# A change to a kernel

A Trainium2 kernel in raw Bass. Each change is traced through the code before it is run; then its result is given, and at the end why.

## The inputs

From the reference program:

~~~python
kernel_name = 'mk_adaln_ffn_d1_seqx_r8_fa4d2c'
_drawn_inputs = setup_inputs
def setup_inputs(seed: int=0):
    np.random.seed(seed)
    _w = jnp.asarray
    def _rec_inputs():
        import jax
        import jax.numpy as jnp
        _rk = jax.random.key(seed)
        x = -0.000125 + 0.9999 * jax.random.normal(jax.random.fold_in(_rk, 1), (128, 32, 512), jnp.float32)
        _lenS = 32 - jax.random.randint(jax.random.fold_in(_rk, 7), (128,), 0, max(1, 32 // 4) + 1, jnp.int32)
        _lenS2 = 32 - jax.random.randint(jax.random.fold_in(_rk, 8), (128,), 0, max(1, 32 // 4) + 1, jnp.int32)
        cond_128 = 0.0061147 + 1.02565 * jax.random.normal(jax.random.fold_in(_rk, 11), (128, 128), jnp.float32)
        fside_S_0 = -0.022604 + 0.987366 * jax.random.normal(jax.random.fold_in(_rk, 12), (32,), jnp.float32)
        return (x, cond_128, fside_S_0)
    x, cond_128, fside_S_0 = _rec_inputs()
    def _L0_cond_setup():
        import jax, jax.numpy as jnp
        import numpy as np
        from jax import lax
        N, C_IN, L = (32, 32, 512)
        C_OUT, K, GROUPS = (32, 9, 4)
        C_DIM, PAD, STRIDE = (128, 4, 1)
        key = jax.random.key(seed)
        k1, k2, k3, k4, k5 = jax.random.split(key, 5)
        x = jax.random.normal(k1, (N, C_IN, L), dtype=jnp.float32)
        c = jax.random.normal(k2, (N, C_DIM), dtype=jnp.float32)
        weight = jax.random.normal(k3, (C_OUT, C_IN // GROUPS, K), dtype=jnp.float32)
        c_weight = jax.random.normal(k4, (C_OUT, C_DIM), dtype=jnp.float32)
        bias = jax.random.normal(k5, (C_OUT,), dtype=jnp.float32)
        return {'x': x, 'c': c, 'weight': weight, 'c_weight': c_weight, 'bias': bias}
    _L0_cond_all = _L0_cond_setup()
    _L0_cond_in = {k: v for k, v in _L0_cond_all.items() if k in ('weight', 'c_weight')}
    del _L0_cond_all
    def _L0_ffn_setup():
        import jax, jax.numpy as jnp
        import numpy as np
        D = 512
        F = 1376
        B, S = (4, 256)
        key = jax.random.key(seed)
        k_x, k_g, k_u, k_d = jax.random.split(key, 4)
        scale = 0.02
        return {'x': jax.random.normal(k_x, (B, S, D), dtype=jnp.float32), 'W_gate': jax.random.normal(k_g, (F, D), dtype=jnp.float32) * scale, 'W_up': jax.random.normal(k_u, (F, D), dtype=jnp.float32) * scale, 'W_down': jax.random.normal(k_d, (D, F), dtype=jnp.float32) * scale}
    _L0_ffn_all = _L0_ffn_setup()
    _L0_ffn_in = {k: v for k, v in _L0_ffn_all.items() if k in ('W_gate', 'W_up', 'W_down')}
    del _L0_ffn_all
    return {'x': x, 'cond_128': cond_128, 'fside_S_0': fside_S_0, 'L0_cond_weight': _L0_cond_in['weight'], 'L0_cond_c_weight': _L0_cond_in['c_weight'], 'L0_ffn_W_gate': _L0_ffn_in['W_gate'], 'L0_ffn_W_up': _L0_ffn_in['W_up'], 'L0_ffn_W_down': _L0_ffn_in['W_down']}
def setup_inputs(seed=0):
    import zlib
    import numpy as np
    out = dict(_drawn_inputs(seed))
    spreads = {}
    factors = {}
    for name, (base, spread) in spreads.items():
        noise = np.random.default_rng([zlib.crc32(name.encode()), seed]).standard_normal(out[name].shape)
        drawn = base * np.exp(spread * noise) if base else spread * noise
        out[name] = jnp.asarray(drawn.astype(out[name].dtype))
    for name, factor in factors.items():
        out[name] = (out[name] * factor).astype(out[name].dtype)
    return out
~~~

## The kernel

This version passes the check below. Parts that the changes do not touch are left out, as marked.

~~~python
from contextlib import ExitStack
import concourse.bass as bass
from concourse import mybir
F32 = mybir.dt.float32
F32R = mybir.dt.float32r
BF16 = mybir.dt.bfloat16
ALU = mybir.AluOpType
ACT = mybir.ActivationFunctionType
P = 128
def adaln_ffn(nc, x, cond, bias, conv_w, ctx_w, w_gate, w_up, w_down, out):
    N, CH, L = x.shape
    _, CG, TAPS = conv_w.shape
    F = w_gate.shape[0]
    G = CH // CG
    PAD = TAPS // 2
    R = P // CG
    KC = L // P
    JJ = P // R
    WB = 4
    STEPS = L // R // WB
    TOK = WB * P
    OB = TOK // N
    FC = -(-F // P)
    HEAD_P = R - PAD
    HEAD0 = HEAD_P * CG
    HALO = TAPS - 1
    QN = HALO + R
    TB0 = (R - HALO) * CG
    ROW = L + PAD
    assert N == P and CG == 8 and R == 16 and KC == 4 and QN % 2 == 0 and CH * CG * TAPS == conv_w.shape[0] * conv_w.shape[1] * conv_w.shape[2]
    def width(fc):
        return min(P, F - fc * P)
    GATE, UP, DOWN = range(3)
    EC = 6
    E = 2 * EC
    PER_STEP = (1, 1, 1, 1, 1, 1, 1, 1)
    NPERM = 3
    PERM_AHEAD = 2
    NLATE = 4
    NDOWN = 2
    assert EC >= 3
    def late_before_up(f):
        return ([(DOWN, 0)] if f == 0 else []) + ([(GATE, f + 2)] if EC <= f + 2 < FC else [])
    def late_after_up(f):
        return ([(UP, f + 2)] if EC <= f + 2 < FC else []) + ([(DOWN, f + 1)] if f + 1 < FC else [])
# ... lines 46 to 48 left out
    UNITS = len(units)
    number = {unit: n for n, unit in enumerate(units)}
    def gu(v):
        return (v % 2, v // 2)
    def permuter(v):
        return "POOL" if v >= E and v % 2 == 1 else "ACT"
    def permuted(v):
        return sum(permuter(w) == permuter(v) for w in range(v + 1))
    def early_at(k):
        first = sum(PER_STEP[:k])
        return range(min(first, E), min(first + PER_STEP[k], E) if k < STEPS else E)
    with ExitStack() as ctx:
        def sb(name, shape, dt=F32, stack=ctx):
            return stack.enter_context(nc.sbuf_tensor(name, shape, dt))
        def ps(name, shape):
            return ctx.enter_context(nc.psum_tensor(name, shape, F32))
        def sem(name):
            return ctx.enter_context(nc.semaphore(name))
# ... lines 67 to 74 left out
        h_hi = sb("h_hi", [P, KC, TOK], F32R)
        h_lo = sb("h_lo", [P, KC, TOK], F32R)
        g_hi = sb("g_hi", [P, 2, TOK], F32R)
        g_lo = sb("g_lo", [P, 2, TOK], F32R)
        stage = sb("stage", [P, 2, KC, TOK])
        with ExitStack() as late:
            w_late = sb("w_late", [P, NLATE, ROW], F32, late)
            perm_late = sb("perm_late", [P, NPERM, L], F32, late)
            down_nat = sb("down_nat", [P, NDOWN, KC, P], F32, late)
        xt_hi = sb("xt_hi", [P, (2 * WB + 1) * P], F32R)
        xt_lo = sb("xt_lo", [P, (2 * WB + 1) * P], F32R)
        x_in = sb("x_in", [P, CG, P])
        x_blk = sb("x_blk", [P, WB, R, CG])
        win = sb("win", [P, JJ, P])
        head = sb("head", [P, P])
        act_f = sb("act_f", [P, TOK])
        res = sb("res", [P, OB, L])
        ctxb = sb("ctxb", [P, G, P])
        toep = sb("toep", [P, G, QN, CG])
        ta_hi = sb("ta_hi", [P, P], F32R)
        ta_lo = sb("ta_lo", [P, P], F32R)
        tb_hi = sb("tb_hi", [P, P], F32R)
        tb_lo = sb("tb_lo", [P, P], F32R)
        ident = sb("ident", [P, P])
        ctx_w_rep = res[:, 0, :].rearrange("d (g p o) -> d g p o", g=G, p=R)
        cond_nat = res[:, 1, 0:P]
        cond_t = res[:, 1, P:2 * P]
        ctx_w_nat = res[0:CH, 1, 256:384]
        conv_w_t = res[0:CG * TAPS, 1, 384:384 + 3 * CH // 2].bitcast(BF16).rearrange("k (a o) -> k a o", a=3)
        conv_w_nat = res[0:CH, 1, 432:432 + CG * TAPS]
        conv_w_rest = res[0:CG * TAPS, 2, 160:160 + 2 * CH].rearrange("k (a o) -> k a o", a=2)
        SEL_W = QN + R - 1
        select = res[0:CG * TAPS, 2, 0:CG * SEL_W // 2].bitcast(BF16).rearrange("k (s c) -> k s c", c=CG)
        bias_nat = res[0:1, 2, 320:320 + CH]
        ones = res[0:1, 2, 352:352 + P]
        bias_rep = res[0:1, 3, :].rearrange("d (g p o) -> d g p o", g=G, p=R)
        acc = ps("acc", [P, OB, L])
        gate_ps = ps("gate_ps", [P, TOK])
        up_ps = ps("up_ps", [P, TOK])
        xt_ps = ps("xt_ps", [P, WB * P])
        conv_ps = ps("conv_ps", [P, WB * P])
        small_in = sem("small_in")
        consts = sem("consts")
        setup_t = sem("setup_t")
        parts = sem("parts")
        setup_c = sem("setup_c")
        setup_mm = sem("setup_mm")
        setup_done = sem("setup_done")
        w_loaded = [sem(f"w_loaded{i}") for i in range(E)]
        late_loaded = [sem(f"late_loaded{i}") for i in range(NLATE)]
        down_loaded = [sem(f"down_loaded{i}") for i in range(NDOWN)]
        w_wrapped = sem("w_wrapped")
        w_permuted = {e: sem(f"w_permuted_{e}") for e in ("ACT", "POOL")}
        w_turned = sem("w_turned")
# ... lines 129 to 134 left out
        x_blocked = sem("x_blocked")
# ... lines 136 to 140 left out
        conv_done = sem("conv_done")
        conv_out = sem("conv_out")
        staged = [[sem(f"staged{half}_{i}") for i in range(KC)] for half in range(2)]
# ... lines 144 to 157 left out
        def weight_views(u, wgu, wd):
            kind, fc = units[u]
            w = width(fc)
            if u < E:
                bank = acc[:, u % OB, :]
            else:
                bank = (xt_ps, conv_ps)[(u - E) % 2][:]
            if kind == DOWN:
                return wd[0:w, fc, :], bank[0:w, :]
            return wgu[:, :, kind, fc * P:fc * P + w], bank.rearrange("p (i f) -> p i f", f=P)[:, :, 0:w]
        CPG = STEPS + 1
        LD = 16
        def split3(hi_w, lo_w, hi_x, lo_x):
            return ((hi_w, hi_x), (lo_w, hi_x), (hi_w, lo_x))
        def x_place(grp, i):
            return x_first[:, i - 1] if isinstance(grp, int) and i > 0 else x_in[:]
        def load_x(eng, grp, i):
            eng.dma_start(x_place(grp, i), x[:, bass.ds(grp * CG, CG), i * P:(i + 1) * P]
                          ).then_inc(x_first_loaded[i] if isinstance(grp, int) else x_loaded, LD)
        def blocks(grp, k):
            if isinstance(grp, int) and k % 2 == 1:
                return act_f[:].rearrange("n (b r c) -> n b r c", b=WB, r=R)
            return x_blk
        def copy_block(copy, grp, k):
            r0 = (k % 2) * WB * R
            copy(blocks(grp, k)[:, :, :, :], x_place(grp, k // 2)[:, :, r0:r0 + WB * R]
                 .rearrange("n c (b r) -> n b r c", r=R)).then_inc(x_blocked, 1)
        def w_nat(v):
            return w_early[:, v, :] if v < E else w_late[:, (v - E) % NLATE, :]
        def w_perm(v):
            return perm_early[:, v % NPERM, :] if v < E else perm_late[:, (v - E) % NPERM, :]
        def permute_w(eng, copy, v):
            w = width(v // 2)
            eng.wait_ge(w_wrapped, v + 1)
            if v >= E + NPERM or NPERM <= v < E:
                eng.wait_ge(w_turned, number[gu(v - NPERM)] + 1)
            elif v >= E:
                eng.wait_ge(conv_done, CPG)
            copy(w_perm(v)[0:w].rearrange("f (i p j) -> f i p j", i=KC, p=R),
                 w_nat(v)[0:w, PAD:ROW].rearrange("f (i j p) -> f i p j", i=KC, p=R)
                 ).then_inc(w_permuted[permuter(v)], 1)
        def load_w(eng, v):
            kind, fc = gu(v)
            w = width(fc)
            if v >= E + NLATE:
                eng.wait_ge(w_turned, number[gu(v - NLATE)] + 1)
            elif v == E:
                eng.wait_ge(conv_done, CPG)
            done = w_loaded[v] if v < E else late_loaded[(v - E) % NLATE]
            eng.dma_start(w_nat(v)[0:w, 0:L], (w_gate, w_up)[kind][fc * P:fc * P + w, :]).then_inc(done, LD)
        def windows(grp, i):
            if isinstance(grp, int) and i in (1, 2):
                return res[:, 2 * i - 2:2 * i, :].rearrange("p a (w n) -> p (a w) n", n=P)
            return win
        block = ctx.enter_context(nc.Block())
        @block.sync
        def _(sp):
            def stage_chunk(grp, i):
                sp.wait_ge(conv_out, CPG * grp + 2 * i + 3)
                for o in range(CG):
                    sp.dma_start(stage[:, o // OB, i, (o % OB) * P:(o % OB + 1) * P],
                                 windows(grp, i)[o:P:CG, :, :]).then_inc(staged[o // OB][i], LD)
            def load_res(blk):
                for tt in range(OB):
                    sp.dma_start(res[:, tt, :], x[:, bass.ds(blk * OB + tt, 1), :]).then_inc(res_loaded[tt], LD)
            def store_y(blk, last=False):
                for tt in range(OB):
                    sp.wait_ge(acc_free, OB * blk + tt + 1)
                    sp.dma_start(out[:, bass.ds(blk * OB + tt, 1), :], res[:, tt, :]).then_inc(y_stored[tt], LD)
                for tt in range(OB):
                    sp.wait_ge(y_stored[tt], LD * (blk + 1))
                if not last:
                    load_res(blk + 1)
            def load_down(fc):
                w = width(fc)
                if fc >= NDOWN:
                    sp.wait_ge(w_turned, number[DOWN, fc - NDOWN] + 1)
                sp.dma_start(down_nat[:, fc % NDOWN, :, 0:w], w_down[:, fc * P:fc * P + w].rearrange("(q d) f -> d q f", d=P)
                             ).then_inc(down_loaded[fc % NDOWN], LD)
            sp.dma_start(conv_w_nat, conv_w.rearrange("o c k -> o (c k)")).then_inc(small_in, LD)
            sp.dma_start(ctx_w_nat, ctx_w).then_inc(small_in, LD)
            sp.dma_start(cond_nat, cond).then_inc(small_in, LD)
            sp.dma_start(bias_nat, bias.rearrange("(a o) -> a o", a=1)).then_inc(small_in, LD)
            load_x(sp, 0, 0)
            for i in range(1, KC):
                load_w(sp, 2 * i - 2)
                load_w(sp, 2 * i - 1)
                load_x(sp, 0, i)
            for v in range(2 * KC - 2, E):
                load_w(sp, v)
            for i in range(KC):
                stage_chunk(0, i)
            for v in range(E, E + NLATE):
                load_w(sp, v)
            for half in range(2):
                sp.wait_ge(staged[half][KC - 1], LD * OB)
            for fc in range(NDOWN):
                load_down(fc)
            for i in (1, 2):
                for half in range(2):
                    sp.wait_ge(staged[half][i], LD * OB)
            load_res(0)
            for kind, fc in units[E:]:
                if kind == DOWN and fc >= NDOWN:
                    load_down(fc)
                elif kind != DOWN and 2 * fc + kind >= E + NLATE:
                    load_w(sp, 2 * fc + kind)
            sp.wait_ge(w_turned, UNITS)
            def iteration(g, conv):
                if conv:
                    sp.wait_ge(x_blocked, STEPS * (g + 1))
                    load_x(sp, g + 1, 0)
                store_y(2 * g)
                if conv:
                    for i in range(KC):
                        if i < KC - 1:
                            sp.wait_ge(x_blocked, STEPS * (g + 1) + 2 * i + 2)
                            load_x(sp, g + 1, i + 1)
                        if i == 0:
                            sp.wait_ge(h_lo_done, 2 * KC * (g + 1))
                        stage_chunk(g + 1, i)
                store_y(2 * g + 1, last=not conv)
# ... lines 280 to 283 left out
        def _(pool):
            pool.memset(ident[:], 0.0).then_inc(consts, 1)
            pool.memset(res[0:CG * TAPS, 2, 0:CG * SEL_W // 2], 0.0).then_inc(consts, 1)
            pool.memset(ones, 1.0).then_inc(consts, 1)
            pool.memset(tb_hi[:, 0:TB0].bitcast(F32), 0.0).then_inc(consts, 1)
            pool.memset(tb_lo[:, 0:TB0].bitcast(F32), 0.0).then_inc(consts, 1)
            pool.wait_ge(consts, 5)
            pool.affine_select(out=ident[:], in_=ident[:], compare_op=ALU.not_equal, fill=1.0, base=0,
                               pattern=[[-1, P]], channel_multiplier=1).then_inc(consts, 1)
            sel = select[:, R - 1:R - 1 + TAPS, :]
            pool.affine_select(out=sel, in_=sel, compare_op=ALU.not_equal, fill=1.0, base=0,
                               pattern=[[-1, TAPS], [-TAPS, CG]], channel_multiplier=1).then_inc(consts, 1)
            def block_x(grp, k):
                if isinstance(grp, int):
                    pool.wait_ge(x_first_loaded[k // 2], LD)
                elif k % 2 == 0:
                    pool.wait_ge(x_loaded, LD * (KC * (grp - 1) + k // 2 + 1))
                if not isinstance(grp, int):
                    pool.wait_ge(x_turned, STEPS * grp + k)
                elif k == 1:
                    pool.wait_ge(x_blocked, 1)
                else:
                    pool.wait_ge(x_turned, k - 1)
                pool.sem_inc(blocking, 1)
                copy_block(pool.tensor_copy, grp, k)
            def wrap_w(v):
                if v < E:
                    pool.wait_ge(w_loaded[v], LD)
                else:
                    pool.wait_ge(late_loaded[(v - E) % NLATE], LD * ((v - E) // NLATE + 1))
                w = width(v // 2)
                pool.tensor_copy(w_nat(v)[0:w, L:ROW], w_nat(v)[0:w, 0:PAD]).then_inc(w_wrapped, 1)
            for v in range(PERM_AHEAD):
                wrap_w(v)
            for k in range(STEPS + 1):
                if k < STEPS - 1:
                    block_x(0, k + 1)
                for u in early_at(k):
                    if u + PERM_AHEAD < E:
                        wrap_w(u + PERM_AHEAD)
            for v in range(E, 2 * FC):
                wrap_w(v)
                if permuter(v) == "POOL":
                    permute_w(pool, pool.tensor_copy, v)
            with pool.Fori(0, G - 1) as g:
                for k in range(STEPS):
                    block_x(g + 1, k)
        @block.tensor
        def _(pe):
            def setup_transposes():
                pe.wait_ge(consts, 7)
                pe.wait_ge(small_in, 4 * LD)
                pe.transpose(xt_ps[0:CG * TAPS, 0:CH], conv_w_nat, ident[0:CH, 0:CH])
                pe.transpose(xt_ps[:, P:P + CH], ctx_w_nat, ident[0:CH, 0:CH])
                pe.transpose(xt_ps[:, 2 * P:3 * P], cond_nat, ident[:]).then_inc(setup_t, 1)
            def setup_products():
                pe.wait_ge(setup_c, 1)
                for q in range(QN):
                    bank, at = (gate_ps, up_ps)[q // (QN // 2)], (q % (QN // 2)) * CH
                    first = QN - 1 - q
                    for n in range(3):
                        mm = pe.matmul(bank[:, at:at + CH], select[:, first:first + R, :], conv_w_t[:, n, :],
                                       start=n == 0, stop=n == 2)
                mm.then_inc(setup_mm, 1)
                for g in range(G):
                    pe.matmul(conv_ps[:, g * P:(g + 1) * P], ctx_w_rep[:, g, :, :], cond_t, start=True, stop=False)
                    mm = pe.matmul(conv_ps[:, g * P:(g + 1) * P], bias_rep[:, g, :, :], ones, start=False, stop=True)
                mm.then_inc(setup_mm, 1)
            def turn_x(grp, k):
                pe.wait_ge(x_blocked, STEPS * grp + k + 1)
                if isinstance(grp, int) and k == 0:
                    pe.wait_ge(setup_c, 1)
                else:
                    pe.wait_ge(xt_lo_done, STEPS * grp + k)
                for b in range(WB):
                    mm = pe.transpose(xt_ps[:, b * P:(b + 1) * P], blocks(grp, k)[:, b, :, :], ident[:])
                mm.then_inc(x_turned, 1)
            def conv_head(grp):
                pe.wait_ge(t_lo_done, grp + 1)
                pe.wait_ge(xt_lo_done, STEPS * grp + 1)
                if isinstance(grp, int):
                    pe.wait_ge(setup_done, 2)
                else:
                    pe.wait_ge(conv_out, CPG * grp)
                passes = split3(tb_hi, tb_lo, xt_hi, xt_lo)
                for n, (t, v) in enumerate(passes):
                    mm = pe.matmul(conv_ps[:, 0:P], t[:], v[:, 0:P], start=n == 0, stop=n == 2)
                mm.then_inc(conv_done, 1)
            def conv_step(grp, k):
                pe.wait_ge(conv_out, CPG * grp + k + 1)
                at = (k % 2) * WB * P
                for n, (t, v) in enumerate(split3(ta_hi, ta_lo, xt_hi, xt_lo)):
                    pe.matmul(conv_ps[:], t[:], v[:, at:at + WB * P], start=n == 0, stop=False)
                cols = (WB if k < STEPS - 1 else WB - 1) * P
                for n, (t, v) in enumerate(split3(tb_hi, tb_lo, xt_hi, xt_lo)):
# ... lines 379 to 382 left out
                    mm = pe.matmul(conv_ps[:, 0:cols], t[:], v[:, at + P:at + P + cols], start=False, stop=n == 2)
                mm.then_inc(conv_done, 1)
            def turn_w(u):
                kind, fc = units[u]
# ... lines 387 to 392 left out
                elif u == E + 1:
                    pe.wait_ge(conv_out, CPG)
                elif u >= OB:
                    pe.wait_ge(w_lo_done, u - OB + 1)
                if kind == DOWN:
                    pe.wait_ge(down_loaded[fc % NDOWN], LD * (fc // NDOWN + 1))
                    for dq in range(KC):
                        mm = pe.transpose(bank[:, dq * P:(dq + 1) * P], down_nat[:, fc % NDOWN, dq, 0:w], ident[:])
                else:
                    v = 2 * fc + kind
                    pe.wait_ge(w_permuted[permuter(v)], permuted(v))
                    for i in range(KC):
                        mm = pe.transpose(bank[:, i, :], w_perm(v)[0:w, i * P:(i + 1) * P], ident[0:w, 0:w])
                mm.then_inc(w_turned, 1)
            def product(bank, which, f, chunks=range(KC), fresh_at=None, last_read=False, new_w=False):
                w = width(f)
                if new_w:
                    pe.wait_ge(w_lo_done, number[which, f] + 1)
                for i in chunks:
# ... lines 412 to 416 left out
                    if last_read and i < KC - 1:
                        mm.then_inc(h_read, 1)
                return mm
            def down(t, blk, half, f, new_w=False):
                pe.wait_ge(g_lo_done, t + 1)
                if new_w:
                    pe.wait_ge(w_lo_done, number[DOWN, f] + 1)
                w = width(f)
                for tt in range(OB):
                    if f == 0 and not new_w:
                        pe.wait_ge(acc_free, OB * blk - OB + tt + 1)
                    at = slice(tt * P, (tt + 1) * P)
                    for n, (gs, wt) in enumerate(((g_hi, wd_hi), (g_hi, wd_lo), (g_lo, wd_hi))):
                        mm = pe.matmul(acc[:, tt, :], gs[0:w, (half * FC + f) % 2, at], wt[0:w, f, :], start=f == 0 and n == 0, stop=f == FC - 1 and n == 2)
                    if f == FC - 1 and tt < OB - 1:
                        mm.then_inc(y_done, 1)
                mm.then_inc(g_read, 1)
            setup_transposes()
            turn_x(0, 0)
            setup_products()
            for k in range(STEPS):
                if k < STEPS - 1:
                    turn_x(0, k + 1)
                for u in early_at(k):
                    turn_w(u)
                if k == 0:
# ... lines 443 to 447 left out
            product(up_ps, UP, 0, range(KC - 1), new_w=True)
            product(gate_ps, GATE, 0, [KC - 1], fresh_at=0).then_inc(gate_done, 1)
            product(up_ps, UP, 0, [KC - 1]).then_inc(up_done, 1)
            def ffn_block(g, half, conv, new_w=False):
                blk = 2 * g + half
                for f in range(FC):
# ... lines 454 to 467 left out
                    if more:
                        pe.wait_ge(g_done, t + 1)
                        product(up_ps, UP, nf, last_read=nf == FC - 1, new_w=new_w and nf > 0).then_inc(up_done, 1)
                    if new_w:
                        for unit in late_after_up(f):
# ... lines 473 to 483 left out
        @block.scalar
        def _(act):
            def hi(dst, src):
                return act.activation(dst, src, ACT.Copy)
            def split_toep(grp):
                if isinstance(grp, int):
                    act.wait_ge(setup_done, 1)
                else:
                    act.wait_ge(conv_done, CPG * grp)
                hi(ta_hi[:], toep[:, bass.ds(grp, 1), HALO:QN, :])
                hi(tb_hi[:, TB0:P], toep[:, bass.ds(grp, 1), 0:HALO, :]).then_inc(t_hi_done, 1)
            def split_x(grp, k):
                if k >= 2:
                    act.wait_ge(conv_done, CPG * grp + k)
                elif not isinstance(grp, int):
                    act.wait_ge(conv_done, CPG * grp)
                act.wait_ge(x_turned, STEPS * grp + k + 1)
                at = (k % 2) * WB * P
                last = hi(xt_hi[:, at:at + WB * P], xt_ps[:])
                if k % 2 == 0 and k > 0:
                    last = hi(xt_hi[:, 2 * WB * P:], xt_ps[:, 0:P])
                last.then_inc(xt_hi_done, 1)
            def split_w(u):
                act.wait_ge(w_turned, u + 1)
                dst, src = weight_views(u, wgu_hi, wd_hi)
                hi(dst, src).then_inc(w_hi_done, 1)
            def split_h(grp, half, first=False):
                blk = 2 * grp + half
                for i in range(KC):
                    act.wait_ge(staged[half][i], LD * OB * (grp + 1))
                    if first:
                        pass
                    elif i < KC - 1:
                        act.wait_ge(h_read, (KC - 1) * (blk - 1) + i + 1)
                    else:
                        act.wait_ge(up_done, FC * blk)
                    hi(h_hi[:, i, :], stage[:, half, i, :]).then_inc(h_hi_done, 1)
            def sigmoid(s, f, first=False):
                act.wait_ge(gate_done, s + 1)
                if not first:
                    act.wait_ge(g_lo_done, s)
                w = width(f)
                act.activation(act_f[0:w, :], gate_ps[0:w, :], ACT.Sigmoid).then_inc(sig_done, 1)
            def split_g(s, f, slot, unused=False):
                act.wait_ge(g_done, s + 1)
                if not unused:
                    act.wait_ge(g_read, s - 1)
                w = width(f)
                hi(g_hi[0:w, slot, :], act_f[0:w, :]).then_inc(g_hi_done, 1)
            def weights(u):
                if u + PERM_AHEAD < E:
                    permute_w(act, hi, u + PERM_AHEAD)
                split_w(u)
            act.wait_ge(consts, 7)
            act.activation(head[0:1, 0:1], ones[0:1, 0:1], ACT.Sigmoid)
            act.wait_ge(x_first_loaded[0], LD)
            copy_block(hi, 0, 0)
            split_x(0, 0)
            for v in range(PERM_AHEAD):
                permute_w(act, hi, v)
            split_toep(0)
            for k in range(STEPS):
# ... lines 546 to 553 left out
            split_g(0, 0, 0, unused=True)
            def ffn_block(g, half, conv, new_w=False):
                for f in range(FC):
                    s, nf = (2 * g + half) * FC + f + 1, (f + 1) % FC
# ... lines 558 to 577 left out
            with act.Fori(0, G - 1) as g:
                ffn_block(g, 1, True)
                ffn_block(g + 1, 0, True)
            ffn_block(G - 1, 1, False)
        @block.vector
        def _(dve):
            def lo(dst, src, hi_part):
                return dve.tensor_tensor(dst, src, hi_part.bitcast(F32), ALU.subtract)
            def turn_small():
                dve.wait_ge(setup_t, 1)
                for n in range(3):
                    rest = xt_ps[0:CG * TAPS, 0:CH] if n == 0 else conv_w_rest[:, n - 1, :]
                    dve.tensor_copy(conv_w_t[:, n, :], rest).then_inc(parts, 1)
                    if n < 2:
                        dve.wait_ge(parts, 2 * n + 1)
                        dve.tensor_tensor(conv_w_rest[:, n, :], rest, conv_w_t[:, n, :], ALU.subtract).then_inc(parts, 1)
                        dve.wait_ge(parts, 2 * n + 2)
                dve.tensor_copy(cond_t, xt_ps[:, 2 * P:3 * P])
                dve.tensor_copy(ctx_w_rep, xt_ps[:, P:P + CH].rearrange("d (g a o) -> d g a o", g=G, a=1)
                                .broadcast_to([P, G, R, CG]))
                dve.wait_ge(small_in, 4 * LD)
                dve.tensor_copy(bias_rep, bias_nat.rearrange("d (g a o) -> d g a o", g=G, a=1)
                                .broadcast_to([1, G, R, CG])).then_inc(setup_c, 1)
            def read_toep():
                dve.wait_ge(setup_mm, 1)
                for n, bank in enumerate((gate_ps, up_ps)):
                    q0 = n * (QN // 2)
                    last = dve.tensor_copy(toep[:, :, q0:q0 + QN // 2, :],
                                           bank[:, 0:QN // 2 * CH].rearrange("p (q g o) -> p g q o", g=G, o=CG))
                last.then_inc(setup_done, 1)
            def read_ctx():
                dve.wait_ge(setup_mm, 2)
                dve.tensor_copy(ctxb[:].rearrange("p g n -> p (g n)"), conv_ps[:]).then_inc(setup_done, 1)
            def split_toep(grp):
                if isinstance(grp, int):
                    dve.wait_ge(setup_done, 1)
                dve.wait_ge(t_hi_done, grp + 1)
                lo(ta_lo[:].rearrange("p (q o) -> p q o", o=CG), toep[:, bass.ds(grp, 1), HALO:QN, :],
                   ta_hi[:].rearrange("p (q o) -> p q o", o=CG))
                lo(tb_lo[:, TB0:P], toep[:, bass.ds(grp, 1), 0:HALO, :], tb_hi[:, TB0:P]).then_inc(t_lo_done, 1)
            def split_x(grp, k):
                dve.wait_ge(xt_hi_done, STEPS * grp + k + 1)
                at = (k % 2) * WB * P
                last = lo(xt_lo[:, at:at + WB * P], xt_ps[:], xt_hi[:, at:at + WB * P])
                if k % 2 == 0 and k > 0:
                    last = lo(xt_lo[:, 2 * WB * P:], xt_ps[:, 0:P], xt_hi[:, 2 * WB * P:])
                last.then_inc(xt_lo_done, 1)
            def split_w(u):
                dve.wait_ge(w_hi_done, u + 1)
                dst, src = weight_views(u, wgu_lo, wd_lo)
                hi_part, _ = weight_views(u, wgu_hi, wd_hi)
                lo(dst, src, hi_part).then_inc(w_lo_done, 1)
            def read_head(grp):
                if isinstance(grp, int):
                    dve.wait_ge(setup_done, 2)
                dve.wait_ge(conv_done, CPG * grp + 1)
                dve.tensor_tensor(head[HEAD0:P, :], conv_ps[HEAD0:P, 0:P], ctxb[HEAD0:P, bass.ds(grp, 1), :],
                                  ALU.add).then_inc(conv_out, 1)
            def read_conv(grp, k):
                i = k // 2
                for half in range(2):
                    if k % 2 == 0 and isinstance(grp, int):
                        if i == KC - 1:
                            dve.wait_ge(staged[half][0], LD * OB)
                    elif k % 2 == 0 and i > 0:
                        dve.wait_ge(staged[half][i - 1], LD * OB * (grp + 1))
                    elif k % 2 == 0:
                        dve.wait_ge(staged[half][KC - 1], LD * OB * grp)
                dve.wait_ge(conv_done, CPG * grp + k + 2)
                to = windows(grp, i)
                w0, n = (k % 2) * WB, WB if k < STEPS - 1 else WB - 1
                last = dve.tensor_tensor(to[:, w0:w0 + n, :], conv_ps[:, 0:n * P].rearrange("p (w n) -> p w n", w=n),
                                         ctxb[:, bass.ds(grp, 1), :].broadcast_to([P, n, P]), ALU.add)
                if k == STEPS - 1:
                    dve.tensor_tensor(to[0:HEAD0, JJ - 1, :], conv_ps[0:HEAD0, n * P:(n + 1) * P],
                                      ctxb[0:HEAD0, bass.ds(grp, 1), :], ALU.add)
                    dve.wait_ge(conv_out, CPG * grp + 1)
                    last = dve.tensor_copy(to[HEAD0:P, JJ - 1, :], head[HEAD0:P, :])
                last.then_inc(conv_out, 1)
            def split_h(blk, half):
                for i in range(KC):
                    dve.wait_ge(h_hi_done, KC * blk + i + 1)
                    lo(h_lo[:, i, :], stage[:, half, i, :], h_hi[:, i, :]).then_inc(h_lo_done, 1)
            def silu(s, f):
                dve.wait_ge(sig_done, s + 1)
                w = width(f)
                dve.tensor_tensor(act_f[0:w, :], gate_ps[0:w, :], act_f[0:w, :], ALU.mult).then_inc(silu_done, 1)
            def gated(s, f):
                dve.wait_ge(up_done, s + 1)
                dve.wait_ge(silu_done, s + 1)
                w = width(f)
                dve.tensor_tensor(act_f[0:w, :], up_ps[0:w, :], act_f[0:w, :], ALU.mult).then_inc(g_done, 1)
            def split_g(s, f, slot):
                dve.wait_ge(g_hi_done, s + 1)
                w = width(f)
                lo(g_lo[0:w, slot, :], act_f[0:w, :], g_hi[0:w, slot, :]).then_inc(g_lo_done, 1)
            def add_residual(blk):
                for tt in range(OB):
                    dve.wait_ge(res_loaded[tt], LD * (blk + 1))
                    if tt < OB - 1:
                        dve.wait_ge(y_done, (OB - 1) * blk + tt + 1)
                    else:
                        dve.wait_ge(g_read, FC * (blk + 1))
                    dve.tensor_tensor(res[:, tt, :], acc[:, tt, :], res[:, tt, :], ALU.add).then_inc(acc_free, 1)
            turn_small()
            split_x(0, 0)
            read_toep()
            split_toep(0)
            read_ctx()
            for k in range(STEPS):
                if k < STEPS - 1:
                    split_x(0, k + 1)
                for u in early_at(k):
                    split_w(u)
                if k == 0:
# ... lines 693 to 699 left out
            split_g(0, 0, 0)
            def ffn_block(g, half, conv, new_w=False):
                blk = 2 * g + half
                for f in range(FC):
# ... lines 704 to 730 left out
_INS = ["x", "cond_128", "fside_S_0", "L0_cond_weight", "L0_cond_c_weight", "L0_ffn_W_gate", "L0_ffn_W_up", "L0_ffn_W_down"]
def kernel(**inputs):
# ... lines 733 to 737 left out
    for name in _INS:
        a = np.ascontiguousarray(inputs[name])
        arrays[f"in_{name}"] = a
        args.append(nc.dram_tensor(f"in_{name}", a.shape, mybir.dt.from_np(a.dtype), kind="ExternalInput").ap())
    args.append(nc.dram_tensor("out_y", inputs["x"].shape, F32, kind="ExternalOutput").ap())
# ... lines 743 to 746 left out
~~~

## The check

Each version is built for the chip and then run in the instruction-level simulator with its race detector on. The run must end, and the outputs must be finite and agree with the reference within bounds. A version can fail by a data race, a semaphore race, a deadlock, NaN or inf, wrong values, a read of memory that it has not written, or a refusal by the build. The simulator fills memory that was never written with NaN and refuses most reads of bytes that still belong to an earlier tile.

## Change 1, to the kernel above

~~~diff
--- before.py
+++ after.py
@@ -78,9 +78,9 @@
         g_lo = sb("g_lo", [P, 2, TOK], F32R)
         stage = sb("stage", [P, 2, KC, TOK])
         with ExitStack() as late:
+            down_nat = sb("down_nat", [P, NDOWN, KC, P], F32, late)
             w_late = sb("w_late", [P, NLATE, ROW], F32, late)
             perm_late = sb("perm_late", [P, NPERM, L], F32, late)
-            down_nat = sb("down_nat", [P, NDOWN, KC, P], F32, late)
         xt_hi = sb("xt_hi", [P, (2 * WB + 1) * P], F32R)
         xt_lo = sb("xt_lo", [P, (2 * WB + 1) * P], F32R)
         x_in = sb("x_in", [P, CG, P])
@@ -90,6 +90,7 @@
         act_f = sb("act_f", [P, TOK])
         res = sb("res", [P, OB, L])
         ctxb = sb("ctxb", [P, G, P])
+        bias_col = sb("bias_col", [P, G, 1])
         toep = sb("toep", [P, G, QN, CG])
         ta_hi = sb("ta_hi", [P, P], F32R)
         ta_lo = sb("ta_lo", [P, P], F32R)
@@ -117,9 +118,14 @@
         consts = sem("consts")
         setup_t = sem("setup_t")
         parts = sem("parts")
-        setup_c = sem("setup_c")
-        setup_mm = sem("setup_mm")
-        setup_done = sem("setup_done")
+        ctx_w_ready = sem("ctx_w_ready")
+        cond_ready = sem("cond_ready")
+        conv_w_ready = sem("conv_w_ready")
+        ctx_mm = sem("ctx_mm")
+        toep_mm = sem("toep_mm")
+        bias_out = sem("bias_out")
+        ctx_done = sem("ctx_done")
+        toep_done = sem("toep_done")
         w_loaded = [sem(f"w_loaded{i}") for i in range(E)]
         late_loaded = [sem(f"late_loaded{i}") for i in range(NLATE)]
         down_loaded = [sem(f"down_loaded{i}") for i in range(NDOWN)]
@@ -191,8 +197,6 @@
             eng.wait_ge(w_wrapped, v + 1)
             if v >= E + NPERM or NPERM <= v < E:
                 eng.wait_ge(w_turned, number[gu(v - NPERM)] + 1)
-            elif v >= E:
-                eng.wait_ge(conv_done, CPG)
             copy(w_perm(v)[0:w].rearrange("f (i p j) -> f i p j", i=KC, p=R),
                  w_nat(v)[0:w, PAD:ROW].rearrange("f (i j p) -> f i p j", i=KC, p=R)
                  ).then_inc(w_permuted[permuter(v)], 1)
@@ -201,20 +205,20 @@
             w = width(fc)
             if v >= E + NLATE:
                 eng.wait_ge(w_turned, number[gu(v - NLATE)] + 1)
-            elif v == E:
-                eng.wait_ge(conv_done, CPG)
             done = w_loaded[v] if v < E else late_loaded[(v - E) % NLATE]
             eng.dma_start(w_nat(v)[0:w, 0:L], (w_gate, w_up)[kind][fc * P:fc * P + w, :]).then_inc(done, LD)
         def windows(grp, i):
             if isinstance(grp, int) and i in (1, 2):
                 return res[:, 2 * i - 2:2 * i, :].rearrange("p a (w n) -> p (a w) n", n=P)
+            if isinstance(grp, int) and i == 0:
+                return x_in
             return win
         block = ctx.enter_context(nc.Block())
         @block.sync
         def _(sp):
-            def stage_chunk(grp, i):
+            def stage_chunk(grp, i, channels=range(CG)):
                 sp.wait_ge(conv_out, CPG * grp + 2 * i + 3)
-                for o in range(CG):
+                for o in channels:
                     sp.dma_start(stage[:, o // OB, i, (o % OB) * P:(o % OB + 1) * P],
                                  windows(grp, i)[o:P:CG, :, :]).then_inc(staged[o // OB][i], LD)
             def load_res(blk):
@@ -230,7 +234,9 @@
                     load_res(blk + 1)
             def load_down(fc):
                 w = width(fc)
-                if fc >= NDOWN:
+                if fc < NDOWN:
+                    sp.wait_ge(conv_done, CPG)
+                else:
                     sp.wait_ge(w_turned, number[DOWN, fc - NDOWN] + 1)
                 sp.dma_start(down_nat[:, fc % NDOWN, :, 0:w], w_down[:, fc * P:fc * P + w].rearrange("(q d) f -> d q f", d=P)
                              ).then_inc(down_loaded[fc % NDOWN], LD)
@@ -246,21 +252,19 @@
             for v in range(2 * KC - 2, E):
                 load_w(sp, v)
             for i in range(KC):
-                stage_chunk(0, i)
-            for v in range(E, E + NLATE):
-                load_w(sp, v)
-            for half in range(2):
-                sp.wait_ge(staged[half][KC - 1], LD * OB)
+                stage_chunk(0, i, range(OB))
             for fc in range(NDOWN):
                 load_down(fc)
-            for i in (1, 2):
-                for half in range(2):
+            for i in range(KC):
+                stage_chunk(0, i, range(OB, CG))
+            for half in range(2):
+                for i in range(KC):
                     sp.wait_ge(staged[half][i], LD * OB)
             load_res(0)
             for kind, fc in units[E:]:
                 if kind == DOWN and fc >= NDOWN:
                     load_down(fc)
-                elif kind != DOWN and 2 * fc + kind >= E + NLATE:
+                elif kind != DOWN:
                     load_w(sp, 2 * fc + kind)
             sp.wait_ge(w_turned, UNITS)
             def iteration(g, conv):
@@ -335,24 +339,29 @@
                 pe.wait_ge(small_in, 4 * LD)
                 pe.transpose(xt_ps[0:CG * TAPS, 0:CH], conv_w_nat, ident[0:CH, 0:CH])
                 pe.transpose(xt_ps[:, P:P + CH], ctx_w_nat, ident[0:CH, 0:CH])
-                pe.transpose(xt_ps[:, 2 * P:3 * P], cond_nat, ident[:]).then_inc(setup_t, 1)
-            def setup_products():
-                pe.wait_ge(setup_c, 1)
+                pe.transpose(gate_ps[:, 0:P], cond_nat, ident[:]).then_inc(setup_t, 1)
+            def ctx_products():
+                pe.wait_ge(ctx_w_ready, 1)
+                pe.wait_ge(cond_ready, 1)
+                for g in range(G):
+                    pe.matmul(conv_ps[:, g * P:(g + 1) * P], ctx_w_rep[:, g, :, :], cond_t, start=True, stop=True)
+                    mm = pe.matmul(up_ps[:, g:g + 1], bias_rep[:, g, :, :], ones[:, 0:1], start=True, stop=True)
+                mm.then_inc(ctx_mm, 1)
+            def toep_products():
+                pe.wait_ge(conv_w_ready, 1)
+                pe.wait_ge(bias_out, 1)
                 for q in range(QN):
                     bank, at = (gate_ps, up_ps)[q // (QN // 2)], (q % (QN // 2)) * CH
                     first = QN - 1 - q
                     for n in range(3):
                         mm = pe.matmul(bank[:, at:at + CH], select[:, first:first + R, :], conv_w_t[:, n, :],
                                        start=n == 0, stop=n == 2)
-                mm.then_inc(setup_mm, 1)
-                for g in range(G):
-                    pe.matmul(conv_ps[:, g * P:(g + 1) * P], ctx_w_rep[:, g, :, :], cond_t, start=True, stop=False)
-                    mm = pe.matmul(conv_ps[:, g * P:(g + 1) * P], bias_rep[:, g, :, :], ones, start=False, stop=True)
-                mm.then_inc(setup_mm, 1)
+                mm.then_inc(toep_mm, 1)
             def turn_x(grp, k):
                 pe.wait_ge(x_blocked, STEPS * grp + k + 1)
                 if isinstance(grp, int) and k == 0:
-                    pe.wait_ge(setup_c, 1)
+                    pe.wait_ge(conv_w_ready, 1)
+                    pe.wait_ge(cond_ready, 1)
                 else:
                     pe.wait_ge(xt_lo_done, STEPS * grp + k)
                 for b in range(WB):
@@ -362,7 +371,7 @@
                 pe.wait_ge(t_lo_done, grp + 1)
                 pe.wait_ge(xt_lo_done, STEPS * grp + 1)
                 if isinstance(grp, int):
-                    pe.wait_ge(setup_done, 2)
+                    pe.wait_ge(ctx_done, 1)
                 else:
                     pe.wait_ge(conv_out, CPG * grp)
                 passes = split3(tb_hi, tb_lo, xt_hi, xt_lo)
@@ -432,8 +441,9 @@
                         mm.then_inc(y_done, 1)
                 mm.then_inc(g_read, 1)
             setup_transposes()
+            ctx_products()
             turn_x(0, 0)
-            setup_products()
+            toep_products()
             for k in range(STEPS):
                 if k < STEPS - 1:
                     turn_x(0, k + 1)
@@ -487,7 +497,7 @@
                 return act.activation(dst, src, ACT.Copy)
             def split_toep(grp):
                 if isinstance(grp, int):
-                    act.wait_ge(setup_done, 1)
+                    act.wait_ge(toep_done, 1)
                 else:
                     act.wait_ge(conv_done, CPG * grp)
                 hi(ta_hi[:], toep[:, bass.ds(grp, 1), HALO:QN, :])
@@ -536,6 +546,10 @@
                 split_w(u)
             act.wait_ge(consts, 7)
             act.activation(head[0:1, 0:1], ones[0:1, 0:1], ACT.Sigmoid)
+            act.wait_ge(setup_t, 1)
+            hi(cond_t, gate_ps[:, 0:P])
+            hi(bias_rep, bias_nat.rearrange("d (g a o) -> d g a o", g=G, a=1).broadcast_to([1, G, R, CG])
+               ).then_inc(cond_ready, 1)
             act.wait_ge(x_first_loaded[0], LD)
             copy_block(hi, 0, 0)
             split_x(0, 0)
@@ -583,34 +597,36 @@
         def _(dve):
             def lo(dst, src, hi_part):
                 return dve.tensor_tensor(dst, src, hi_part.bitcast(F32), ALU.subtract)
-            def turn_small():
+            def copy_ctx_w():
                 dve.wait_ge(setup_t, 1)
+                dve.tensor_copy(ctx_w_rep, xt_ps[:, P:P + CH].rearrange("d (g a o) -> d g a o", g=G, a=1)
+                                .broadcast_to([P, G, R, CG])).then_inc(ctx_w_ready, 1)
+            def split_conv_w():
                 for n in range(3):
                     rest = xt_ps[0:CG * TAPS, 0:CH] if n == 0 else conv_w_rest[:, n - 1, :]
-                    dve.tensor_copy(conv_w_t[:, n, :], rest).then_inc(parts, 1)
+                    last = dve.tensor_copy(conv_w_t[:, n, :], rest)
                     if n < 2:
+                        last.then_inc(parts, 1)
                         dve.wait_ge(parts, 2 * n + 1)
                         dve.tensor_tensor(conv_w_rest[:, n, :], rest, conv_w_t[:, n, :], ALU.subtract).then_inc(parts, 1)
                         dve.wait_ge(parts, 2 * n + 2)
-                dve.tensor_copy(cond_t, xt_ps[:, 2 * P:3 * P])
-                dve.tensor_copy(ctx_w_rep, xt_ps[:, P:P + CH].rearrange("d (g a o) -> d g a o", g=G, a=1)
-                                .broadcast_to([P, G, R, CG]))
-                dve.wait_ge(small_in, 4 * LD)
-                dve.tensor_copy(bias_rep, bias_nat.rearrange("d (g a o) -> d g a o", g=G, a=1)
-                                .broadcast_to([1, G, R, CG])).then_inc(setup_c, 1)
+                last.then_inc(conv_w_ready, 1)
+            def read_ctx():
+                dve.wait_ge(ctx_mm, 1)
+                dve.tensor_copy(bias_col[:, :, 0], up_ps[:, 0:G]).then_inc(bias_out, 1)
+                dve.wait_ge(bias_out, 1)
+                dve.tensor_tensor(ctxb[:], conv_ps[:].rearrange("p (g n) -> p g n", g=G),
+                                  bias_col[:].broadcast_to([P, G, P]), ALU.add).then_inc(ctx_done, 1)
             def read_toep():
-                dve.wait_ge(setup_mm, 1)
+                dve.wait_ge(toep_mm, 1)
                 for n, bank in enumerate((gate_ps, up_ps)):
                     q0 = n * (QN // 2)
                     last = dve.tensor_copy(toep[:, :, q0:q0 + QN // 2, :],
                                            bank[:, 0:QN // 2 * CH].rearrange("p (q g o) -> p g q o", g=G, o=CG))
-                last.then_inc(setup_done, 1)
-            def read_ctx():
-                dve.wait_ge(setup_mm, 2)
-                dve.tensor_copy(ctxb[:].rearrange("p g n -> p (g n)"), conv_ps[:]).then_inc(setup_done, 1)
+                last.then_inc(toep_done, 1)
             def split_toep(grp):
                 if isinstance(grp, int):
-                    dve.wait_ge(setup_done, 1)
+                    dve.wait_ge(toep_done, 1)
                 dve.wait_ge(t_hi_done, grp + 1)
                 lo(ta_lo[:].rearrange("p (q o) -> p q o", o=CG), toep[:, bass.ds(grp, 1), HALO:QN, :],
                    ta_hi[:].rearrange("p (q o) -> p q o", o=CG))
@@ -629,20 +645,19 @@
                 lo(dst, src, hi_part).then_inc(w_lo_done, 1)
             def read_head(grp):
                 if isinstance(grp, int):
-                    dve.wait_ge(setup_done, 2)
+                    dve.wait_ge(ctx_done, 1)
                 dve.wait_ge(conv_done, CPG * grp + 1)
                 dve.tensor_tensor(head[HEAD0:P, :], conv_ps[HEAD0:P, 0:P], ctxb[HEAD0:P, bass.ds(grp, 1), :],
                                   ALU.add).then_inc(conv_out, 1)
             def read_conv(grp, k):
                 i = k // 2
                 for half in range(2):
-                    if k % 2 == 0 and isinstance(grp, int):
-                        if i == KC - 1:
-                            dve.wait_ge(staged[half][0], LD * OB)
-                    elif k % 2 == 0 and i > 0:
+                    if k % 2 == 0 and i > 0 and not isinstance(grp, int):
                         dve.wait_ge(staged[half][i - 1], LD * OB * (grp + 1))
-                    elif k % 2 == 0:
+                    elif k % 2 == 0 and not isinstance(grp, int):
                         dve.wait_ge(staged[half][KC - 1], LD * OB * grp)
+                if k == 0 and isinstance(grp, int):
+                    dve.wait_ge(x_blocked, 2)
                 dve.wait_ge(conv_done, CPG * grp + k + 2)
                 to = windows(grp, i)
                 w0, n = (k % 2) * WB, WB if k < STEPS - 1 else WB - 1
@@ -679,11 +694,12 @@
                     else:
                         dve.wait_ge(g_read, FC * (blk + 1))
                     dve.tensor_tensor(res[:, tt, :], acc[:, tt, :], res[:, tt, :], ALU.add).then_inc(acc_free, 1)
-            turn_small()
+            copy_ctx_w()
+            split_conv_w()
+            read_ctx()
             split_x(0, 0)
             read_toep()
             split_toep(0)
-            read_ctx()
             for k in range(STEPS):
                 if k < STEPS - 1:
                     split_x(0, k + 1)
~~~

### Trace

1. Hunks in order.
- Late stack reordered: `down_nat`, `w_late`, `perm_late`; these alias the tensors allocated after the stack closes.
- New `bias_col`; eight semaphores replace `setup_c`, `setup_mm`, `setup_done`.
- `permute_w`, `load_w`: waits on `conv_done` dropped.
- `windows(0, 0)` is now `x_in`.
- `stage_chunk` takes `channels`; `load_down` waits `conv_done` for fc < 2; sync prologue reordered.
- PE: cond transpose into `gate_ps`; `ctx_products` (bias into `up_ps[:, g]`), `toep_products`; waits in `turn_x`, `conv_head`; new order.
- ACT: copies `cond_t`, `bias_rep`, increments `cond_ready`.
- DVE: `copy_ctx_w`, `split_conv_w`, `read_ctx`; `read_conv` waits; new order.

2. Constants: G=4, STEPS=8, CPG=9, TOK=512, OB=4, FC=11, E=12, ROW=516, QN=24, JJ=8.

3. Byte offsets per partition from the stack base, taking the later tensors to start at the freed base, without padding. New late layout: `down_nat` 0–4096, `w_late` 4096–12352 (slots of 2064 at 4096, 6160, 8224, 10288), `perm_late` 12352–18496 (slots of 2048 at 12352, 14400, 16448). Beneath: `xt_hi` 0–4608, `xt_lo` 4608–9216, `x_in` 9216–13312, `x_blk` 13312–15360, `win` 15360–19456. `head` and `act_f` start above 18496. The old comparison: `down_nat` sat at 14400–18496 over `win`, which explains the old wait on `staged[half][KC - 1]` before `load_down`; the model is consistent.

4. `down_nat` now covers `xt_hi` only. Readers of `xt_hi`: PE conv and DVE `split_x`. `load_down` waits `conv_done >= 9`, the last conv step. Does that cover DVE's read? The step reads `xt_lo` chunk 7, whose wait lies in the left-out part of `conv_step`; `turn_x` shows `xt_lo_done` up to 7. The same `conv_done` condition guarded these bytes for `w_late` before.

5. First `w_late` loads, v=12..15, lose their wait. They overwrite `xt_hi`, `xt_lo` and `x_in` (now window 0, read by stage DMAs). All are issued from the `units[E:]` loop, after `sp.wait_ge(staged[half][i], LD * OB)` for both halves and all i, each at 64 with exactly four DMAs counted, and after the `conv_done` wait in `load_down(0)`. That wait loop closes it. The `elif kind != DOWN` covers every v ≥ 12. For v ≥ 16 the wait on `w_turned` of v−4 points to a unit loaded earlier; with `load_down(0), (1)` issued first, no cycle shows in the printed orders.

6. `permute_w` for v=12..14 writes over the tail of `x_in`, `x_blk` and `win`. It waits `w_wrapped >= v+1`; `wrap_w(v)` waits `late_loaded`, which follows the staged waits of step 5. So staging of window 3 out of `win` has completed, and `conv_done >= 9` follows all `turn_x` reads of `x_blk`. The chain is transitive and holds.

7. `x_in` as window: shape [P, 8, P] equals [P, JJ, P]. Its earlier readers are `copy_block(hi, 0, 0)` on ACT and `block_x(0, 1)` on POOL. `read_conv(0, 0)` waits `x_blocked >= 2`. POOL's k=1 waits `x_blocked >= 1`, k=2 waits `x_turned >= 1`... can k=2 supply the second increment? Its copy follows k=1 on POOL; value 2 is the value `turn_x(0, 1)` already waits for, and the DVE has passed `split_x(0, 1)`, which follows that turn. The overwrite is ordered either way. `win` is now first written at i=3, so the dropped `staged[half][0]` wait guards nothing. The next load into `x_in` follows `sp.wait_ge(w_turned, UNITS)`.

8. Split staging: half-0 DMAs wait `conv_out` 3, 5, 7, 9; the second pass repeats met waits. `load_res(0)` overwrites windows 1, 2 only after the staged loop. No progress of half 1 depends on later sync work.

9. ACT reads `bias_nat`, `gate_ps[:, 0:P]`. It waits `setup_t`, incremented by the last transpose, which came after `pe.wait_ge(small_in, 64)`. `bias_nat` is landed. At that time DVE reads `xt_ps`, a different bank from `gate_ps`. `cond_ready` sits on the second ACT instruction; the Trainium skill's "PSUM — Partial Sum Buffer" gives the ScalarE queue as strict FIFO, and the increment is attached to an engine instruction. `cond_t` at res[:,1,128:256] and `bias_rep` at res[0,3,:] do not overlap live inputs.

10. Is `gate_ps` rewritten by `toep_products` before ACT has read it? PE has already passed `cond_ready` in `ctx_products`. Is `up_ps` rewritten before DVE reads the bias? `pe.wait_ge(bias_out, 1)` closes that.

11. `ctx_products` reads `ctx_w_rep` (ready), `cond_t`, `bias_rep` (ready), `ones` (consts 7 passed in `setup_transposes`). Each matmul has start and stop; clearing bits leaves earlier columns' data. The bias matmul: lhsT [1,128], rhs `ones[:, 0:1]` [1,1], plain fp32, out [128,1] at a 4-byte offset. Result: up_ps[(p,o), g] = bias[8g+o], the same per-partition value the old second matmul added. The Trainium skill does not say a single-column fp32 matmul is refused; a small build risk stays.

12. `read_ctx`: copy of `up_ps[:, 0:4]` to `bias_col[:, :, 0]`, then `dve.wait_ge(bias_out, 1)` before reading it, the same-engine wait that "VectorE: DVE Perf Modes" requires. The add has one PSUM input and one SBUF broadcast, legal. `ctx_mm` rides the last matmul; matmuls complete in program order. During the `conv_ps` read PE writes `xt_ps`, `gate_ps`, `up_ps`; `conv_head` waits `ctx_done`.

13. `turn_x(0, 0)` overwrites `xt_ps`. DVE reads of it: `copy_ctx_w` (PE passed `ctx_w_ready`) and n=0 of `split_conv_w` (before `parts` 2, before `conv_w_ready`). `parts` waits 1,2,3,4 match four increments.

14. Setup scratch in `res` against windows 1, 2: `read_conv(0, 2)` follows `conv_done`, later than all setup matmuls on PE.

15. Cycle check. DVE: ctx_w, conv_w, `read_ctx` needs `ctx_mm`; PE needs `ctx_w_ready`, `cond_ready`, both dependent on `setup_t` only. `turn_x(0,0)` needs ACT's `copy_block`, which needs `x_first_loaded[0]`. `toep_products` needs `bias_out`, given in `read_ctx`. DVE `split_x(0,0)` needs ACT `split_x`, then `read_toep`. ACT `permute_w(0..1)` needs POOL wraps only. Later, ACT `split_h` of block 0 needs half 0, staged first; late permutes need loads that sync issues without waiting on the FFN. `turn_w` for u = E and the `ffn_block` bodies are left out.

16. Weighing: each dropped wait has a replacement chain or guards nothing now, and the setup arithmetic is mathematically unchanged. The riskiest new access is the `w_late` load over `x_in` while staging reads it, closed by `sp.wait_ge(staged[half][i], LD * OB)` over all i. Remaining risk: the one-column matmul at build and left-out lines. The forecast is a pass.

Verdict before the run: it passes the check (chance of passing: 77 in 100).

### Result

The version passed the check.

## Why change 1 passed

A near version failed with a data race:

~~~text
PsumBankConflict: PSUM bank conflict (core 0): Activation READ(xt_ps) and the earlier DVE READ(xt_ps) both use PSUM bank 6, partitions 0-31, and nothing orders them: the earlier instruction is DVE instruction #2 and engine Activation is only synchronized with DVE instructions through #0.
Prior Instruction I-3648 : DVE TensorCopy out=[dt.bfloat16@res_set+1792:[[4096, 72], [1, 32]]] in=[dt.float32@xt_ps_set:[[512, 72], [1, 32]]]  update:S[parts]++1
Current Instruction I-3028 : ACT Activation wait:S[setup_t]>=1 out=[dt.float32@res_set+640:[[2048, 128], [1, 128]]] in=[dt.float32@xt_ps_set+256:[[512, 128], [1, 128]], 0, 1, 0] func=ActivationFunctionType.Copy 
~~~

From that version to this one:

~~~diff
--- before.py
+++ after.py
@@ -340,5 +340,5 @@
                 pe.transpose(xt_ps[0:CG * TAPS, 0:CH], conv_w_nat, ident[0:CH, 0:CH])
                 pe.transpose(xt_ps[:, P:P + CH], ctx_w_nat, ident[0:CH, 0:CH])
-                pe.transpose(xt_ps[:, 2 * P:3 * P], cond_nat, ident[:]).then_inc(setup_t, 1)
+                pe.transpose(gate_ps[:, 0:P], cond_nat, ident[:]).then_inc(setup_t, 1)
             def ctx_products():
                 pe.wait_ge(ctx_w_ready, 1)
@@ -548,5 +548,5 @@
             act.activation(head[0:1, 0:1], ones[0:1, 0:1], ACT.Sigmoid)
             act.wait_ge(setup_t, 1)
-            hi(cond_t, xt_ps[:, 2 * P:3 * P])
+            hi(cond_t, gate_ps[:, 0:P])
             hi(bias_rep, bias_nat.rearrange("d (g a o) -> d g a o", g=G, a=1).broadcast_to([1, G, R, CG])
                ).then_inc(cond_ready, 1)
~~~

The change moved the `cond_t` copy from VectorE to ScalarE, and after `setup_t` both engines read PSUM with no wait between them.

The rule is in the Trainium skill, "PSUM — Partial Sum Buffer": two engines on one bank and quadrant collide, even two reads of disjoint columns. The message agrees.

In the near version, I-3028 is `hi(cond_t, xt_ps[:, 2 * P:3 * P])`, reading columns 256 to 383 after waiting only on `setup_t`. I-3648 reads columns 0 to 31 of `xt_ps` on 72 partitions and increments `parts`, which matches the n=0 copy into `conv_w_t` in `split_conv_w`. The columns differ, but both lie in bank 6.

Two lines keep this version right: `pe.transpose(gate_ps[:, 0:P], cond_nat, ident[:])` and `hi(cond_t, gate_ps[:, 0:P])`. ScalarE reads `gate_ps` while VectorE reads `xt_ps`. The next writer of `gate_ps`, `toep_products`, follows `pe.wait_ge(cond_ready, 1)`, and VectorE's `read_toep` waits on `toep_mm`.

The original kernel also put cond in `xt_ps`, but `turn_small` made every setup read of it on VectorE alone.

The other exposed place, the late weight loads, follows `sp.wait_ge(staged[half][i], LD * OB)` for all i. A chip run: not run.

The trace in hindsight. Steps 9 and 10 decided it: "DVE reads `xt_ps`, a different bank from `gate_ps`", then the `cond_ready` wait. Step 9 did not state the collision rule, and step 16 ranked the `w_late` load as riskiest instead.

One clause of step 15 is false: "late permutes need loads that sync issues without waiting on the FFN". `load_w` for v >= 16 and `load_down` for fc >= 2 wait on `w_turned` for late units, and PE turns late units inside `ffn_block`. Step 5 had already noted the wait for v >= 16. What holds is that these waits form no cycle.

Step 3 assumed unpadded reuse of the freed stack base, and steps 4 to 6 rest on that layout. Step 4 leaned on the left-out wait in `conv_step` and on the old code. Step 5 leaned on the left-out `units`, step 7 on the left-out call of `read_conv`, and step 15 on `turn_w` and `ffn_block`.

The pass settles, for the build and simulator only, step 11's one-column matmul and those left-out orders.

To carry over. When a PSUM read moves to another engine, list every other engine's access to that bank and quadrant in the same window, including reads and disjoint columns. Each pair needs a separate bank or quadrant, or a semaphore between them.
